# A change to a kernel

A Trainium2 kernel in Tile for eight cores. Each change is traced through the code before it is run; then its result is given, and at the end why.

## The reference

~~~python
import numpy as np
import jax
import jax.numpy as jnp
def _softmax(x, axis=-1):
    return jax.nn.softmax(x, axis=axis)
def _gelu(x):
    return jax.nn.gelu(x, approximate=True)
def _silu(x):
    return jax.nn.silu(x)
def _sigmoid(x):
    return jax.nn.sigmoid(x)
def _layernorm(x, axis=-1, eps=1e-05):
    m = jnp.mean(x, axis=axis, keepdims=True)
    v = jnp.var(x, axis=axis, keepdims=True)
    return (x - m) / jnp.sqrt(v + eps)
def _scatter_add(tgt, idx, src, axis=0):
    return tgt.at[idx].add(src)
def _segment_sum(src, seg, n):
    return jax.ops.segment_sum(src, seg, n)
kernel_name = 'mk_flamingo_gated_d1_seqx_r2_df3764'
def setup_float32(seed: int=0):
    np.random.seed(seed)
    _w = jnp.asarray
    def _rec_inputs():
        import jax
        import jax.numpy as jnp
        _rk = jax.random.key(0)
        x = 7.22e-05 + 1 * jax.random.normal(jax.random.fold_in(_rk, 1), (16, 256, 512), jnp.float32)
        _lenS = 256 - jax.random.randint(jax.random.fold_in(_rk, 7), (16,), 0, max(1, 256 // 4) + 1, jnp.int32)
        _lenS2 = 256 - jax.random.randint(jax.random.fold_in(_rk, 8), (16,), 0, max(1, 256 // 4) + 1, jnp.int32)
        _ctx_1024P = jax.random.normal(jax.random.fold_in(_rk, 11), (16, 16, 512), jnp.float32)
        _ctx_1024c = jax.random.dirichlet(jax.random.fold_in(_rk, 511), 0.3 * jnp.ones((16,), jnp.float32), (16, 256))
        _ctx_1024t = jnp.einsum('bsk,bkd->bsd', _ctx_1024c, _ctx_1024P)
        _ctx_1024t = _ctx_1024t * jax.lax.rsqrt(jnp.mean(jnp.square(_ctx_1024t)) + 1e-12) * 0.953939
        ctx_1024 = 4.13588e-05 + 0.999923 * (_ctx_1024t + 0.3 * jax.random.normal(jax.random.fold_in(_rk, 611), (16, 256, 512), jnp.float32))
        _g = jax.random.normal(jax.random.fold_in(_rk, 9001), (2, 1), jnp.float32)
        _g = jnp.sign(_g) * jnp.maximum(jnp.abs(_g), 1.0) + (_g == 0) * 1.0
        g_xattn = _g[0]
        g_ffn = _g[1]
        return (x, ctx_1024, g_xattn, g_ffn)
    x, ctx_1024, g_xattn, g_ffn = _rec_inputs()
    def _L0_xattn_setup():
        import jax, jax.numpy as jnp
        import numpy as np
        EMBED_DIM = 512
        B, QL, KL = (4, 1024, 1024)
        key = jax.random.key(0)
        k1, k2, k3, k4 = jax.random.split(key, 4)
        hidden_states = jax.random.normal(k1, (B, QL, EMBED_DIM), dtype=jnp.float32)
        decoder_hidden_states = jax.random.normal(k2, (B, KL, EMBED_DIM), dtype=jnp.float32)
        Wq = jax.random.normal(k3, (EMBED_DIM, EMBED_DIM), dtype=jnp.float32) * (1.0 / np.sqrt(EMBED_DIM))
        Wkv = jax.random.normal(k4, (EMBED_DIM, 2 * EMBED_DIM), dtype=jnp.float32) * (1.0 / np.sqrt(EMBED_DIM))
        return {'hidden_states': hidden_states, 'decoder_hidden_states': decoder_hidden_states, 'Wq': Wq, 'Wkv': Wkv}
    _L0_xattn_all = _L0_xattn_setup()
    _L0_xattn_in = {k: v for k, v in _L0_xattn_all.items() if k in ('Wq', 'Wkv')}
    del _L0_xattn_all
    def _L0_ffn_setup():
        import jax, jax.numpy as jnp
        import numpy as np
        K = 2
        key = jax.random.key(0)
        ks = jax.random.split(key, 9)
        B, S, D, O, E = (4, 512, 512, 512, 8)
        sc = 0.02
        return {'x': jax.random.normal(ks[0], (B, S, D), dtype=jnp.float32), 'gate_w': jax.random.normal(ks[1], (D, E), dtype=jnp.float32) * sc, 'gate_b': jax.random.normal(ks[2], (E,), dtype=jnp.float32) * sc, 'w1': jax.random.normal(ks[3], (E, D, O), dtype=jnp.float32) * sc, 'b1': jax.random.normal(ks[4], (E, O), dtype=jnp.float32) * sc, 'w2': jax.random.normal(ks[5], (E, O, O), dtype=jnp.float32) * sc, 'b2': jax.random.normal(ks[6], (E, O), dtype=jnp.float32) * sc, 'w3': jax.random.normal(ks[7], (E, O, O), dtype=jnp.float32) * sc, 'b3': jax.random.normal(ks[8], (E, O), dtype=jnp.float32) * sc}
    _L0_ffn_all = _L0_ffn_setup()
    _L0_ffn_in = {k: v for k, v in _L0_ffn_all.items() if k in ('gate_w', 'gate_b', 'w1', 'b1', 'w2', 'b2', 'w3', 'b3')}
    del _L0_ffn_all
    return {'x': x, 'ctx_1024': ctx_1024, 'g_xattn': g_xattn, 'g_ffn': g_ffn, 'L0_xattn_Wq': _L0_xattn_in['Wq'], 'L0_xattn_Wkv': _L0_xattn_in['Wkv'], 'L0_ffn_gate_w': _L0_ffn_in['gate_w'], 'L0_ffn_gate_b': _L0_ffn_in['gate_b'], 'L0_ffn_w1': _L0_ffn_in['w1'], 'L0_ffn_b1': _L0_ffn_in['b1'], 'L0_ffn_w2': _L0_ffn_in['w2'], 'L0_ffn_b2': _L0_ffn_in['b2'], 'L0_ffn_w3': _L0_ffn_in['w3'], 'L0_ffn_b3': _L0_ffn_in['b3']}
def reference_float32(x, ctx_1024, g_xattn, g_ffn, L0_xattn_Wq, L0_xattn_Wkv, L0_ffn_gate_w, L0_ffn_gate_b, L0_ffn_w1, L0_ffn_b1, L0_ffn_w2, L0_ffn_b2, L0_ffn_w3, L0_ffn_b3):
    import jax
    import jax.numpy as jnp
    def _L0_xattn_ref(hidden_states, decoder_hidden_states, Wq, Wkv):
        import jax, jax.numpy as jnp
        import numpy as np
        EMBED_DIM = 512
        B, QL, KL = (4, 1024, 1024)
        d = Wq.shape[0]
        scale = 1.0 / np.sqrt(d)
        query = hidden_states @ Wq
        kv = decoder_hidden_states @ Wkv
        key, value = jnp.split(kv, 2, axis=-1)
        scores = jnp.einsum('bqd,bkd->bqk', query, key) * scale
        w = jax.nn.softmax(scores, axis=-1)
        return jnp.einsum('bqk,bkd->bqd', w, value)
    def _L0_ffn_ref(x, gate_w, gate_b, w1, b1, w2, b2, w3, b3):
        import jax, jax.numpy as jnp
        import numpy as np
        K = 2
        E = gate_w.shape[-1]
        logits = jnp.einsum('bsd,de->bse', x, gate_w) + gate_b
        probs = jax.nn.softmax(logits, axis=1)
        vals, idx = jax.lax.top_k(probs, K)
        h = jax.nn.relu(jnp.einsum('bsd,edo->ebso', x, w1) + b1[:, None, None, :])
        h = jax.nn.relu(jnp.einsum('ebso,eop->ebsp', h, w2) + b2[:, None, None, :])
        y = jax.nn.relu(jnp.einsum('ebso,eop->ebsp', h, w3) + b3[:, None, None, :])
        onehot = jax.nn.one_hot(idx, E, dtype=x.dtype)
        w_tok = jnp.einsum('bske,bsk->bse', onehot, vals)
        ind = onehot.max(axis=2)
        v = jnp.einsum('ebso,bse->eo', y, w_tok)
        out = jnp.einsum('bse,eo->bso', ind, v)
        return out
    x = x + jnp.tanh(g_xattn[0]) * _L0_xattn_ref(_layernorm(x, axis=-1), ctx_1024, L0_xattn_Wq, L0_xattn_Wkv)
    x = x + jnp.tanh(g_ffn[0]) * _L0_ffn_ref(_layernorm(x, axis=-1), L0_ffn_gate_w, L0_ffn_gate_b, L0_ffn_w1, L0_ffn_b1, L0_ffn_w2, L0_ffn_b2, L0_ffn_w3, L0_ffn_b3)
    return x
_drawn_inputs = setup_float32
def setup_float32(seed=0):
    import zlib
    import numpy as np
    out = dict(_drawn_inputs(seed))
    spreads = {}
    factors = {'L0_ffn_gate_b': 64.0, 'L0_ffn_w1': 3.963, 'L0_ffn_b1': 8.0, 'L0_ffn_b2': 3.525}
    for name, (base, spread) in spreads.items():
        noise = np.random.default_rng([zlib.crc32(name.encode()), seed]).standard_normal(out[name].shape)
        drawn = base * np.exp(spread * noise) if base else spread * noise
        out[name] = jnp.asarray(drawn.astype(out[name].dtype))
    for name, factor in factors.items():
        out[name] = (out[name] * factor).astype(out[name].dtype)
    return out
def setup_inputs():
    return {k: jnp.asarray(v).astype(jnp.bfloat16) for k, v in setup_float32(0).items()}
def reference(**inputs):
    out = reference_float32(**{k: v.astype(jnp.float32) for k, v in inputs.items()})
    return jax.tree.map(lambda v: v.astype(jnp.bfloat16), out)
~~~

## The kernel

This version passes the check below.

~~~python
from contextlib import ExitStack
from concourse import mybir
import concourse.bass as bass
from concourse.masks import make_identity
F32 = mybir.dt.float32
I32 = mybir.dt.int32
BF = mybir.dt.bfloat16
FH = mybir.dt.float16
AF = mybir.ActivationFunctionType
OP = mybir.AluOpType
AX = mybir.AxisListType
ET = mybir.EngineType
E = 8
SL = 56
BLK = 5 * SL
NCOL = 296
XC = 128
DC = 8 * SL
ALL = [list(range(8))]
def input_shard_spec():
    r = ("core_a", "core_b", "hbm")
    return {"x": (r, None, None), "ctx_1024": (r, None, None)}
def kernel(tc, ins, outs):
    nc = tc.nc
    out = outs[0][:].flatten_outer_dims()
    x = ins["x"][:].flatten_outer_dims()
    ctx = ins["ctx_1024"][:].flatten_outer_dims()
    scale = 512 ** -0.5
    with ExitStack() as st:
        cst = st.enter_context(tc.tile_pool(name="cst", bufs=1))
        sm = st.enter_context(tc.tile_pool(name="sm", bufs=4))
        ps = st.enter_context(tc.tile_pool(name="ps", bufs=1, space=bass.MemoryType.PSUM))
        def T(shape, dt, name):
            return cst.tile(shape, dt, name=name)
        def pmm(name="mm"):
            return ps.tile([128, 512], F32, tag="mm", name=name, bufs=5)
        def ptp(shape, dt):
            return ps.tile(shape, dt, tag="tp", name="tp", bufs=3)
        xs = T([128, 4, 512], BF, "xs")
        cs = T([128, 4, 512], BF, "cs")
        wq = T([128, 4, 512], BF, "wq")
        wkv = T([128, 4, 1024], BF, "wkv")
        gw = T([128, 4, 8], BF, "gw")
        g2 = T([128, 2], BF, "g2")
        brow = T([12, 128], BF, "brow")
        wkvd = ins["L0_xattn_Wkv"][:].rearrange("(c p) d -> p c d", p=128)
        def rows(t, b):
            return t[256 * b : 256 * b + 256, :].rearrange("(c p) d -> p c d", p=128)
        nc.sync.dma_start(out=xs[:, 0:2, :], in_=rows(x, 0))
        nc.scalar.dma_start(out=cs[:, 0:2, :], in_=rows(ctx, 0))
        nc.sync.dma_start(out=wkv[:, :, 0:256], in_=wkvd[:, :, 0:256])
        nc.sync.dma_start(out=wkv[:, :, 256:512], in_=wkvd[:, :, 256:512])
        nc.sync.dma_start(out=wq[:], in_=ins["L0_xattn_Wq"][:].rearrange("(c p) d -> p c d", p=128))
        for i, n in enumerate(("g_xattn", "g_ffn")):
            nc.scalar.dma_start(out=g2[:, i : i + 1], in_=ins[n][:].unsqueeze(0).to_broadcast([128, 1]))
        nc.sync.dma_start(out=xs[:, 2:4, :], in_=rows(x, 1))
        nc.sync.dma_start(out=wkv[:, :, 512:1024], in_=wkvd[:, :, 512:1024])
        nc.sync.dma_start(out=cs[:, 2:4, :], in_=rows(ctx, 1))
        nc.sync.dma_start(out=gw[:], in_=ins["L0_ffn_gate_w"][:].rearrange("(c p) e -> p c e", p=128))
        pid = nc.sync.partition_id()
        for i, n in enumerate(("L0_ffn_b1", "L0_ffn_b2", "L0_ffn_b3")):
            nc.sync.dma_start(out=brow[4 * i : 4 * i + 4, :], in_=ins[n][:][bass.ds(pid, 1), :].rearrange("e (c p) -> (e c) p", p=128))
        W = {}
        for l in (1, 2, 3):
            W[l] = T([128, 4, 512], BF, f"w{l}")
            nc.sync.dma_start(out=W[l][:], in_=ins[f"L0_ffn_w{l}"][:][bass.ds(pid, 1), :, :].rearrange("e (c p) d -> p (e c) d", p=128))
        st.enter_context(tc.manual_schedule(engines={ET.PE, ET.Activation, ET.DVE, ET.Pool}))
        idf = T([128, 128], F32, "idf")
        idb = T([128, 128], BF, "idb")
        idh = T([128, 128], FH, "idh")
        mhalf = T([128, 2], F32, "mhalf")
        nc.vector.memset(mhalf[:], -0.5)
        zero = T([128, 512], BF, "zero")
        nc.vector.memset(zero[:], 0.0)
        make_identity(nc, idf[:])
        nc.vector.tensor_copy(out=idb[:], in_=idf[:])
        nc.vector.tensor_copy(out=idh[:], in_=idf[:])
        warm = T([128, 2], F32, "warm")
        ones = T([128, 128], FH, "ones")
        half = T([128, 128], BF, "half")
        nc.vector.memset(ones[:], 1.0)
        nc.vector.memset(half[:], 0.5)
        upper = T([128, 128], BF, "upper")
        nc.gpsimd.affine_select(out=upper[:], in_=ones[:], pattern=[[1, 128]], compare_op=OP.is_gt, fill=0.0, base=0, channel_multiplier=-1)
        nc.gpsimd.affine_select(out=upper[:], in_=upper[:], pattern=[[1, 128]], compare_op=OP.not_equal, fill=-1024.0, base=0, channel_multiplier=-1)
        iota = T([128, SL], FH, "iota")
        nc.gpsimd.iota(iota[:], pattern=[[1, SL]], base=-1024, channel_multiplier=0, allow_small_or_imprecise_dtypes=True)
        tg = T([128, 2], F32, "tg")
        m8 = [T([128, 2, 8], F32, f"m8{b}") for b in range(2)]
        dense, send, recv, every = [], [], [], []
        for b in range(2):
            send.append(send[0] if b else [T([128, 8, 5, SL], BF, f"send{j}") for j in range(2)])
            recv.append([T([128, 8, 5, SL], BF, f"recv{b}{j}") for j in range(2)])
            every.append(T([128, 8, 2, 512], BF, f"every{b}"))
            dense.append([T([128, 5, DC], BF, f"dense{b}{j}") for j in range(2)])
        cnts = [T([128, 2, 8], I32, f"cnts{b}") for b in range(2)]
        rcnt = [T([128, 8, 2], I32, f"rcnt{b}") for b in range(2)]
        one8 = T([1, 8], F32, "one8")
        nc.vector.memset(one8[:], 1.0)
        indp = T([128, 4, 32], BF, "indp")
        vrep = T([128, 4, 4, 32], F32, "vrep")
        indT = T([128, 4, 128], BF, "indT")
        indall = T([128, 8, 4, 128], BF, "indall")
        vacc = T([128, 4, 5], F32, "vacc")
        wall = T([128, 8, 4], FH, "wall")
        wsend = T([128, 8, 4], FH, "wsend")
        over = T([1, 8], F32, "over")
        limit = T([1, 2, 8], F32, "limit")
        nc.vector.memset(vacc[:, :, 4:5], 0.0)
        nc.vector.memset(limit[:, :, 0:4], SL / 2)
        nc.vector.memset(limit[:, 0, 4:8], NCOL / 2)
        nc.vector.memset(limit[:, 1, 4:8], (NCOL + XC) / 2)
        vown = T([128, 4], F32, "vown")
        vall = [T([128, 8, 2], F32, f"vall{hf}") for hf in range(2)]
        wsum = T([128, 4], F32, "wsum")
        bias = T([128, 3, 4], F32, "bias")
        nb3 = T([128, 4], F32, "nb3")
        h = T([128, 4, 512], FH, "h")
        hT = T([128, 4, 512], FH, "hT")
        cT = T([128, 4, 512], BF, "cT")
        qT = T([128, 4, 512], FH, "qT")
        kT = T([128, 4, 512], FH, "kT")
        v = T([128, 4, 512], FH, "v")
        P = T([128, 4, 256], FH, "P")
        PT = T([128, 2, 2, 256], FH, "PT")
        dg = T([128, 4, 128], FH, "dg")
        x1b = T([128, 4, 512], BF, "x1b")
        h2 = T([128, 4, 512], FH, "h2")
        h2T = T([128, 4, 512], FH, "h2T")
        ind = T([128, 4, 8], BF, "ind")
        hs = [[[T([128, 4, NCOL], BF, f"h{l}{j}{b}") for j in range(2)] for b in range(l + 1)] for l in range(2)]
        wtok = T([128, 4, 8], FH, "wtok")
        cc = st.enter_context(tc.collective(
            replica_groups=ALL, sems=12, stream="all",
            shared_outs=[t[:] for t in (*recv[0], *recv[1], *every, *rcnt, indall, wall, *vall)]))
        def bcast(i, dst, src, **pat):
            inc = cc.remote_dma_broadcast_einops(dst, src, remote_sem=cc.sems[i], **pat)
            cc.wait_inc(cc.sems[i], inc, acquire=[dst])
        def mmgroup(out, pairs):
            for i, (l, r) in enumerate(pairs):
                nc.tensor.matmul(out, lhsT=l, rhs=r, start=(i == 0), stop=(i == len(pairs) - 1))
        def stats(srcs, between=None):
            st6 = sm.tile([128, 2, 6], F32, tag="st6", name="st6")
            mv = sm.tile([128, 2, 2], F32, tag="mv", name="mv")
            rs = sm.tile([128, 2], F32, tag="rs", name="rs")
            for j in range(2):
                nc.vector.bn_stats(out=st6[:, j, :], in_=srcs[j])
                if j == 0 and between:
                    between()
            for j in range(2):
                nc.vector.bn_aggr(out=mv[:, j, :], in_=st6[:, j, :])
            nc.vector.tensor_scalar(out=rs[:], in0=mv[:, :, 1], scalar1=1e-5, scalar2=None, op0=OP.add)
            nc.gpsimd.tensor_tensor(out=rs[:], in0=rs[:], in1=mhalf[:], op=OP.pow)
            return mv, rs
        def normalize(dst, src, mv, rs, j):
            nc.vector.tensor_scalar(out=dst, in0=src, scalar1=mv[:, j, 0:1], scalar2=rs[:, j : j + 1], op0=OP.subtract, op1=OP.mult)
        def transpose4(src, dst, c, ident, dt, copy):
            pt = ptp([128, 4, 128], dt)
            for k in range(4):
                nc.tensor.transpose(pt[:, k, :], src[:, c, 128 * k : 128 * k + 128], ident[:])
            copy(out=dst[:, :, 128 * c : 128 * c + 128], in_=pt[:])
        def trC(c):
            transpose4(cs, cT, c, idb, BF, nc.vector.tensor_copy if c == 1 else nc.scalar.copy)
        def trC_mm(c):
            pt = ptp([128, 4, 128], BF)
            for k in range(4):
                nc.tensor.transpose(pt[:, k, :], cs[:, c, 128 * k : 128 * k + 128], idb[:])
            return pt
        def stats1(b, between=None):
            return stats([xs[:, 2 * b + j, :] for j in range(2)], between)
        def norm1(b, mv, rs):
            for j in range(2):
                normalize(h[:, 2 * b + j, :], xs[:, 2 * b + j, :], mv, rs, j)
        def trH(c):
            transpose4(h, hT, c, idh, FH, nc.vector.tensor_copy)
        def proj_mm(w, src, b, o2, js=(0, 1), p=None):
            p = p or pmm()
            for j in js:
                o = 128 * (2 * o2 + j)
                mmgroup(p[:, 256 * j : 256 * j + 256], [(w[:, k, o : o + 128], src[:, k, 256 * b : 256 * b + 256]) for k in range(4)])
            return p
        def proj_out(p, dst, b, o2, copy, **kw):
            copy(out=dst[:, 2 * o2 : 2 * o2 + 2, 256 * b : 256 * b + 256], in_=p[:].rearrange("p (j t) -> p j t", j=2), **kw)
        def proj(w, src, dst, b, o2, copy, **kw):
            proj_out(proj_mm(w, src, b, o2), dst, b, o2, copy, **kw)
        def K(b, o2):
            proj(wkv, cT, kT, b, o2, nc.scalar.copy)
        def Q(b, o2, dve):
            if dve:
                proj(wq, hT, qT, b, o2, lambda out, in_: nc.vector.tensor_scalar_mul(out=out, in0=in_, scalar1=scale))
            else:
                proj(wq, hT, qT, b, o2, nc.scalar.mul, mul=scale)
        def Q1(b, p):
            t = slice(256 * b, 256 * b + 256)
            nc.scalar.mul(out=qT[:, 2, t], in_=p[:, 0:256], mul=scale)
            nc.vector.tensor_scalar_mul(out=qT[:, 3, t], in0=p[:, 256:512], scalar1=scale)
        def SC(b):
            ps = [pmm("sc") for _ in range(2)]
            for o2 in range(2):
                for j in range(2):
                    q = 2 * b + j
                    for o in (2 * o2, 2 * o2 + 1):
                        nc.tensor.matmul(ps[j][:, 0:256], lhsT=qT[:, o, 128 * q : 128 * q + 128], rhs=kT[:, o, 256 * b : 256 * b + 256], start=(o == 0), stop=(o == 3))
            return ps
        def smax(b, ps):
            nmx = sm.tile([128, 2], F32, tag="nmx", name="nmx")
            for j in range(2):
                nc.vector.reduce_max(out=nmx[:, j : j + 1], in_=ps[j][:, 0:256], axis=AX.X, negate=True)
            return nmx
        def softmax(b, ps, nmx):
            for j in range(2):
                rsum = sm.tile([128, 1], F32, tag="rsum", name="rsum")
                nc.scalar.activation(out=P[:, 2 * b + j, :], in_=ps[j][:, 0:256], func=AF.Exp, bias=nmx[:, j : j + 1], scale=1.0, accum_out=rsum[:])
                nc.vector.reciprocal(out=rsum[:], in_=rsum[:])
                nc.vector.tensor_scalar(out=dg[:, 2 * b + j, :], in0=idh[:], scalar1=rsum[:], scalar2=tg[:, 0:1], op0=OP.mult, op1=OP.mult)
        def V(c):
            p = pmm("pv")
            mmgroup(p[:], [(cT[:, k, 128 * c : 128 * c + 128], wkv[:, k, 512:1024]) for k in range(4)])
            nc.scalar.copy(out=v[:, c, :], in_=p[:])
        def PTr(b):
            pt = ptp([128, 2, 2, 128], F32)
            for j in range(2):
                for k in range(2):
                    nc.tensor.matmul(pt[:, k, j, :], lhsT=P[:, 2 * b + j, 128 * k : 128 * k + 128], rhs=dg[:, 2 * b + j, :], start=True, stop=True)
            copy0 = nc.scalar.copy if b else nc.vector.tensor_copy
            copy0(out=PT[:, b, 0], in_=pt[:, 0].rearrange("p j q -> p (j q)"))
            nc.vector.tensor_copy(out=PT[:, b, 1], in_=pt[:, 1].rearrange("p j q -> p (j q)"))
        def PV0(b):
            pas = []
            for j in range(2):
                pa = pmm("pa")
                nc.tensor.matmul(pa[:], lhsT=idb[:], rhs=xs[:, 2 * b + j, :], start=True, stop=False)
                pas.append(pa)
            return pas
        def PV(b, pas):
            for j in range(2):
                for k in range(2):
                    nc.tensor.matmul(pas[j][:], lhsT=PT[:, b, k, 128 * j : 128 * j + 128], rhs=v[:, 2 * b + k, :], start=False, stop=(k == 1))
        def warmup(n):
            pw = pmm("pw")
            for _ in range(n):
                nc.tensor.matmul(pw[:], lhsT=zero[:, 0:128], rhs=zero[:], start=True, stop=True)
        def ln2(b, pas):
            mv, rs = stats([p[:] for p in pas])
            normalize(h2[:, 2 * b, :], pas[0][:], mv, rs, 0)
            if b == 0:
                nm = sm.tile([128, 1], F32, tag="nm", name="nm")
                nc.gpsimd.tensor_scalar(out=nm[:], in0=mv[:, 1, 0:1], scalar1=rs[:, 1:2], scalar2=-1.0, op0=OP.mult, op1=OP.mult)
                nc.scalar.activation(out=h2[:, 2 * b + 1, :], in_=pas[1][:], func=AF.Identity, bias=nm[:], scale=rs[:, 1:2])
            else:
                normalize(h2[:, 2 * b + 1, :], pas[1][:], mv, rs, 1)
        def x1copy(b, pas):
            for j in range(2):
                nc.scalar.copy(out=x1b[:, 2 * b + j, :], in_=pas[j][:])
        def trH2(b, j):
            transpose4(h2, h2T, 2 * b + j, idh, FH, nc.vector.tensor_copy if b or j else nc.scalar.copy)
        def LG(b):
            lg = pmm("lg")
            mmgroup(lg[0:8, 0:256], [(gw[:, k, :], h2T[:, k, 256 * b : 256 * b + 256]) for k in range(4)])
            lmx = sm.tile([8, 1], F32, tag="lmx", name="lmx")
            ls = sm.tile([8, 1], F32, tag="ls", name="ls")
            pr = sm.tile([8, 256], F32, tag="pr", name="pr", bufs=2)
            nc.vector.reduce_max(out=lmx[:], in_=lg[0:8, 0:256], axis=AX.X, negate=True)
            nc.scalar.activation(out=pr[:], in_=lg[0:8, 0:256], func=AF.Exp, bias=lmx[:], scale=1.0, accum_out=ls[:])
            return pr, ls
        def D8(pr, ls):
            d8 = sm.tile([8, 8], F32, tag="d8", name="d8")
            nc.vector.reciprocal(out=ls[:], in_=ls[:])
            nc.vector.tensor_scalar_mul(out=d8[:], in0=idf[0:8, 0:8], scalar1=ls[:])
            return pr, d8
        def PR(b, pr, d8):
            pp = ptp([128, 2, 8], F32)
            for j in range(2):
                nc.tensor.matmul(pp[:, j, :], lhsT=pr[:, 128 * j : 128 * j + 128], rhs=d8[:], start=True, stop=True)
            prt = sm.tile([128, 2, 8], F32, tag="prt", name="prt")
            sel = sm.tile([128, 2, 8], F32, tag="selm", name="selm")
            nc.vector.tensor_copy(out=prt[:], in_=pp[:])
            for j in range(2):
                nc.vector.max(out=m8[b][:, j, :], in_=prt[:, j, :])
            nc.vector.memset(m8[b][:, :, 2:8], -1.0)
            for j in range(2):
                nc.vector.match_replace(out=sel[:, j, :], in_to_replace=m8[b][:, j, :], in_values=prt[:, j, :], imm_value=-2.0)
            ib = ind[:, 2 * b : 2 * b + 2, :]
            nc.vector.tensor_scalar(out=ib, in0=sel[:], scalar1=-1.5, scalar2=None, op0=OP.is_lt)
            return prt
        def POS(b, prt):
            ib = ind[:, 2 * b : 2 * b + 2, :]
            pc = ptp([128, 2, 2, 8], F32)
            nc.tensor.matmul(pc[:, 0], lhsT=upper[:], rhs=ib, start=True, stop=True)
            nc.tensor.matmul(pc[:, 1], lhsT=half[:], rhs=ib, start=True, stop=True)
            Ss = []
            for j in range(2):
                S = sm.tile([128, 8, SL], FH, tag="S", name="S", bufs=2)
                nc.vector.tensor_tensor(out=S[:], in0=iota[:].unsqueeze(1).to_broadcast([128, 8, SL]), in1=pc[:, 0, j, :].unsqueeze(2).to_broadcast([128, 8, SL]), op=OP.is_equal)
                Ss.append(S)
                if j == 0:
                    nc.vector.tensor_scalar(out=cnts[b][:], in0=pc[:, 1], scalar1=0.25, scalar2=None, op0=OP.add)
                    nc.vector.tensor_tensor(out=wtok[:, 2 * b : 2 * b + 2, :], in0=prt[:], in1=ib, op=OP.mult)
            bcast(b, rcnt[b][:], cnts[b][:], rearrange="R p c S -> S p R c")
            nc.gpsimd.tensor_copy(out=indp[:, 2 * b : 2 * b + 2, 0:8], in_=ib)
            nc.gpsimd.tensor_copy(out=wsend[:, :, 2 * b : 2 * b + 2], in_=wtok[:, 2 * b : 2 * b + 2, :].rearrange("p c e -> p e c"))
            return Ss
        def SEL(b, j, S):
            c = 2 * b + j
            for k in range(5):
                p = pmm("sel")
                if k < 4:
                    nc.tensor.matmul(p[:, 0 : 8 * SL], lhsT=h2[:, c, 128 * k : 128 * k + 128], rhs=S[:], start=True, stop=True)
                else:
                    for e in range(8):
                        nc.tensor.matmul(p[:, SL * e : SL * e + SL], lhsT=wtok[:, c, e : e + 1].to_broadcast([128, 128]), rhs=S[:, e, :], start=True, stop=True)
                (nc.vector.tensor_copy if k % 2 else nc.scalar.copy)(out=send[b][j][:, :, k, :], in_=p[:, 0 : 8 * SL].rearrange("p (e s) -> p e s", e=8))
        def SEND(b, j):
            fl = lambda t: t[:].rearrange("p r k s -> p r (k s)")
            bcast(2 + 2 * b + j, fl(recv[b][j]), fl(send[b][j]), rearrange="R p S f -> S p R f")
        def X1(b):
            bcast(6 + b, every[b][:].rearrange("p r c d -> p r (c d)"), x1b[:, 2 * b : 2 * b + 2, :].rearrange("p c d -> p (c d)"), repeat="R p f -> S p R f")
        def offsets(b):
            offs = []
            for j in range(2):
                inc = sm.tile([1, 8], F32, tag="inc", name="inc")
                off = sm.tile([1, 8], I32, tag="off", name="off")
                rc = rcnt[b][0:1, :, j]
                nc.vector.tensor_tensor_scan(out=inc[:], data0=one8[:], data1=rc, initial=0.0, op0=OP.mult, op1=OP.add)
                nc.vector.memset(off[:, 0:1], 0)
                nc.vector.tensor_scalar(out=off[:, 1:8], in0=inc[:, 0:7], scalar1=2.0, scalar2=float(DC - SL), op0=OP.mult, op1=OP.min)
                offs.append((off, inc))
            return offs
        def overflow(b, offs):
            for j, (_, inc) in enumerate(offs):
                i = 2 * b + j
                nc.vector.reduce_max(out=over[:, i : i + 1], in_=rcnt[b][0:1, :, j], axis=AX.X)
                nc.vector.tensor_copy(out=over[:, 4 + i : 5 + i], in_=inc[:, 7:8])
        def compact(b, j, offs):
            et = ((ET.Pool, ET.Activation), (ET.DVE, ET.Pool))[b][j]
            copy = ((nc.gpsimd.tensor_copy, nc.scalar.copy), (nc.vector.tensor_copy, nc.gpsimd.tensor_copy))[b][j]
            _, rg = nc.values_load_multi_w_load_instructions(offs[j][0][:], engines=[et], min_val=0, max_val=DC - SL, skip_runtime_bounds_check_because="clipped to DC - SL")
            for r in range(8):
                dst = dense[b][j][:, :, 0:SL] if r == 0 else dense[b][j][:, :, bass.ds(rg[r], SL)]
                copy(out=dst, in_=recv[b][j][:, r])
        def layer(b, l, j, os=range(4)):
            src = (dense[b][j], hs[0][0][j])[l]
            for o in os:
                p = pmm("ff")
                mmgroup(p[:, 0:NCOL], [(W[l + 1][:, k, 128 * o : 128 * o + 128], src[:, k, 0:NCOL]) for k in range(4)])
                nc.scalar.activation(out=hs[l][b * l][j][:, o, :], in_=p[:, 0:NCOL], func=AF.Relu, bias=bias[:, l, o : o + 1], scale=1.0)
        def layer3(b, j, os=range(4)):
            for o in os:
                p = pmm("ff")
                mmgroup(p[:, 0:NCOL], [(W[3][:, k, 128 * o : 128 * o + 128], hs[1][b][j][:, k, 0:NCOL]) for k in range(4)])
                junk = sm.tile([128, NCOL], BF, tag="junk", name="junk")
                nc.vector.scalar_tensor_tensor(out=junk[:], in0=p[:, 0:NCOL], scalar=nb3[:, o : o + 1], in1=dense[b][j][:, 4, 0:NCOL], op0=OP.max, op1=OP.mult, accum_out=vacc[:, o, 2 * b + j : 2 * b + j + 1])
        def long_lists():
            xw = T([128, 1], F32, "xw")
            xall = wkv[:].rearrange("p c d -> p (c d)")[:, 0 : 20 * XC].rearrange("p (k n s) -> p k n s", k=5, n=4)
            for b in range(2):
                for j in range(2):
                    nc.scalar.copy(out=xall[:, :, 2 * b + j], in_=dense[b][j][:, :, NCOL : NCOL + XC])
            xall = xall.rearrange("p k n s -> p k (n s)")
            for l, (src, dst) in enumerate(((xall, cT), (cT, cs), (cs, None))):
                for o in range(4):
                    p = ptp([128, 512], F32)
                    mmgroup(p[:], [(W[l + 1][:, k, 128 * o : 128 * o + 128], src[:, k, :]) for k in range(4)])
                    if l < 2:
                        nc.scalar.activation(out=dst[:, o, :], in_=p[:], func=AF.Relu, bias=bias[:, l, o : o + 1], scale=1.0)
                    else:
                        nc.vector.scalar_tensor_tensor(out=qT[:, 0, :], in0=p[:], scalar=nb3[:, o : o + 1], in1=xall[:, 4, :], op0=OP.max, op1=OP.mult, accum_out=vacc[:, o, 4:5])
            nc.vector.reduce_sum(out=xw[:], in_=xall[:, 4, :], axis=AX.X)
            nc.vector.tensor_add(out=wst[:], in0=wst[:], in1=xw[:])
        def dense_path():
            for b in range(2):
                for j in range(2):
                    nc.vector.memset(dense[b][j][:, 4, :], 0.0)
            nc.vector.memset(vacc[:], 0.0)
            nc.vector.memset(wst[:], 0.0)
            vs = T([128, 4], F32, "vs")
            ws = T([128, 1], F32, "ws")
            vt = T([128, 4], F32, "vt")
            wt = T([128, 1], F32, "wt")
            wc = T([128, 4], FH, "wc")
            nc.vector.memset(vs[:], 0.0)
            nc.vector.memset(ws[:], 0.0)
            with tc.For_i(0, 8) as r:
                nc.vector.tensor_copy(out=wc[:].unsqueeze(1), in_=wall[:, bass.ds(r, 1), :])
                for b in range(2):
                    nc.vector.tensor_copy(out=xs[:, 2 * b : 2 * b + 2, :].unsqueeze(1), in_=every[b][:, bass.ds(r, 1)])
                for b in range(2):
                    norm1(b, *stats1(b))
                for c in range(4):
                    trH(c)
                p = ptp([128, 512], F32)
                for c in range(4):
                    nc.tensor.matmul(p[:, 128 * c : 128 * c + 128], lhsT=wc[:, c : c + 1].to_broadcast([128, 128]), rhs=idh[:], start=True, stop=True)
                wr = kT[:, 0, :]
                nc.vector.tensor_copy(out=wr, in_=p[:])
                for l, (src, dst) in enumerate(((hT, cT), (cT, cs), (cs, None))):
                    for o in range(4):
                        p = ptp([128, 512], F32)
                        mmgroup(p[:], [(W[l + 1][:, k, 128 * o : 128 * o + 128], src[:, k, :]) for k in range(4)])
                        if l < 2:
                            nc.scalar.activation(out=dst[:, o, :], in_=p[:], func=AF.Relu, bias=bias[:, l, o : o + 1], scale=1.0)
                        else:
                            nc.vector.scalar_tensor_tensor(out=qT[:, 0, :], in0=p[:], scalar=nb3[:, o : o + 1], in1=wr, op0=OP.max, op1=OP.mult, accum_out=vt[:, o : o + 1])
                nc.vector.reduce_sum(out=wt[:], in_=wr, axis=AX.X)
                nc.vector.tensor_add(out=vs[:], in0=vs[:], in1=vt[:])
                nc.vector.tensor_add(out=ws[:], in0=ws[:], in1=wt[:])
            nc.vector.scalar_tensor_tensor(out=vacc[:, :, 4], in0=bias[:, 2, :], scalar=ws[:], in1=vs[:], op0=OP.mult, op1=OP.add)
        def weights(b):
            for j in range(2):
                nc.vector.reduce_sum(out=wsum[:, 2 * b + j : 2 * b + j + 1], in_=dense[b][j][:, 4, 0:NCOL], axis=AX.X)
        nc.scalar.activation(out=warm[:], in_=mhalf[:], func=AF.Exp)
        warmup(7)
        trC(0)
        l0 = stats1(0)
        trC(1)
        K(0, 0)
        norm1(0, *l0)
        trH(0)
        trH(1)
        K(0, 1)
        l1 = stats1(1)
        Q(0, 0, True)
        nc.scalar.activation(out=tg[:], in_=g2[:], func=AF.Tanh)
        Q1(0, proj_mm(wq, hT, 0, 1))
        nc.gpsimd.memset(indp[:], 0.0)
        for j in range(2):
            nc.gpsimd.memset(dense[0][j][:], 0.0)
        sc0 = SC(0)
        m0 = smax(0, sc0)
        softmax(0, sc0, m0)
        V(0)
        V(1)
        t2 = trC_mm(2)
        PTr(0)
        nc.scalar.copy(out=cT[:, :, 256:384], in_=t2[:])
        trC(3)
        pa0 = PV0(0)
        norm1(1, *l1)
        PV(0, pa0)
        K(1, 0)
        ln2(0, pa0)
        K(1, 1)
        nc.gpsimd.memset(vrep[:], 0.0)
        nc.gpsimd.memset(indT[:], 0.0)
        for j in range(2):
            nc.gpsimd.memset(dense[1][j][:], 0.0)
        trH(2)
        trH2(0, 0)
        trH2(0, 1)
        trH(3)
        x1copy(0, pa0)
        lg0 = LG(0)
        V(2)
        bT = ptp([128, 12], BF)
        nc.tensor.transpose(bT[:], brow[:], idb[0:12, 0:12])
        lg0 = D8(*lg0)
        prt0 = PR(0, *lg0)
        Q(1, 0, False)
        S0 = POS(0, prt0)
        q11 = proj_mm(wq, hT, 1, 1, (0,))
        SEL(0, 0, S0[0])
        SEND(0, 0)
        proj_mm(wq, hT, 1, 1, (1,), q11)
        Q1(1, q11)
        SEL(0, 1, S0[1])
        SEND(0, 1)
        X1(0)
        off0 = offsets(0)
        sc1 = SC(1)
        m1 = smax(1, sc1)
        softmax(1, sc1, m1)
        V(3)
        nc.scalar.copy(out=bias[:].rearrange("p l c -> p (l c)"), in_=bT[:])
        nc.scalar.mul(out=nb3[:], in_=bT[:, 8:12], mul=-1.0)
        PTr(1)
        pa1 = PV0(1)
        PV(1, pa1)
        warmup(2)
        compact(0, 0, off0)
        ln2(1, pa1)
        compact(0, 1, off0)
        layer(0, 0, 0)
        trH2(1, 0)
        layer(0, 0, 1, (0,))
        trH2(1, 1)
        layer(0, 0, 1, (1,))
        lg1 = LG(1)
        lg1 = D8(*lg1)
        layer(0, 0, 1, (2, 3))
        layer(0, 1, 0, (0,))
        x1copy(1, pa1)
        prt1 = PR(1, *lg1)
        layer(0, 1, 0, (1, 2))
        S1 = POS(1, prt1)
        layer(0, 1, 0, (3,))
        SEL(1, 0, S1[0])
        SEND(1, 0)
        SEL(1, 1, S1[1])
        SEND(1, 1)
        bcast(11, wall[:], wsend[:], rearrange="R p S f -> S p R f")
        X1(1)
        layer(0, 1, 1)
        off1 = offsets(1)
        compact(1, 1, off1)
        compact(1, 0, off1)
        pit = ptp([128, 128], BF)
        nc.tensor.transpose(pit[:], indp[:].rearrange("p c e -> p (c e)"), idb[:])
        for c in range(4):
            rw = slice(32 * c, 32 * c + 32)
            nc.vector.tensor_copy(out=indT[rw, c, :], in_=pit[rw, :])
        bcast(8, indall[:].rearrange("p r c t -> p r (c t)"), indT[:].rearrange("p c t -> p (c t)"), repeat="R p f -> S p R f")
        layer3(0, 0, (0, 1))
        layer3(0, 1, (0, 1))
        overflow(0, off0)
        overflow(1, off1)
        weights(0)
        weights(1)
        flag = sm.tile([1, 2], I32, tag="flag", name="flag")
        exceed = sm.tile([1, 2, 8], F32, tag="exceed", name="exceed")
        nc.vector.tensor_tensor(out=exceed[:], in0=over[:].unsqueeze(1).to_broadcast([1, 2, 8]), in1=limit[:], op=OP.is_gt)
        nc.vector.reduce_max(out=flag[:], in_=exceed[:], axis=AX.X)
        for l in range(2):
            for j in range(2):
                layer(1, l, j)
        wst = sm.tile([128, 1], F32, tag="wst", name="wst")
        nc.vector.reduce_sum(out=wst[:], in_=wsum[:], axis=AX.X)
        def sendv(hf):
            o = slice(2 * hf, 2 * hf + 2)
            nc.vector.reduce_sum(out=vown[:, o], in_=vacc[:, o, :], axis=AX.X)
            nc.vector.scalar_tensor_tensor(out=vown[:, o], in0=bias[:, 2, o], scalar=wst[:], in1=vown[:, o], op0=OP.mult, op1=OP.add)
            bcast((9, 10)[hf], vall[hf][:], vown[:, o], repeat="R p f -> S p R f")
        engines = [ET.PE, ET.Activation, ET.DVE, ET.Pool, ET.SP]
        any_over = nc.values_load(flag[0:1, 0:1], min_val=0, max_val=1, engines=engines)
        with tc.If(any_over > 0, preferred_fallthrough_block=False):
            long_lists()
            chunk_over = nc.values_load(flag[0:1, 1:2], min_val=0, max_val=1, engines=engines)
            with tc.If(chunk_over > 0):
                dense_path()
        for j in range(2):
            layer3(1, j, (0, 1))
        sendv(0)
        vb = T([128, 512], BF, "vb")
        outv = out.rearrange("(r c p) d -> p r c d", r=8, c=4)
        def vcopy(hf):
            nc.vector.tensor_copy(out=vrep[:, 2 * hf : 2 * hf + 2, :, 0:8], in_=vall[hf][:].rearrange("p e o -> p o e").unsqueeze(2).to_broadcast([128, 2, 4, 8]))
        def vrows(hf):
            vp = ptp([128, 256], F32)
            for o in range(2):
                nc.tensor.transpose(vp[:, 128 * o : 128 * o + 128], vrep[:, 2 * hf + o].rearrange("p g e -> p (g e)"), idf[:])
            nc.scalar.activation(out=vb[:, 256 * hf : 256 * hf + 256], in_=vp[:], func=AF.Copy, scale=tg[:, 1:2])
        def xr(hf, c, r):
            return every[c // 2][:, r : r + 2, c % 2, 256 * hf : 256 * hf + 256]
        def rows2(p):
            return p[:].rearrange("p (r d) -> p r d", r=2)
        late = [(b, j, o) for b in range(2) for j in range(2) for o in (2, 3)]
        for n, (b, j, o) in enumerate(late[:6]):
            if n == 4:
                vcopy(0)
            if n == 5:
                vrows(0)
            layer3(b, j, (o,))
        blocks = [t[:, a : a + 2, :].rearrange("p a (b d) -> p (a b) d", d=256) for t in (xs, cs, cT, wq) for a in (0, 2)]
        blocks += [wkv[:, a, :].rearrange("p (b d) -> p b d", d=256) for a in range(4)]
        for hf in range(2):
            for i in range(16):
                if hf == 0 and i in (6, 9):
                    b, j, o = late[4 + i // 3]
                    layer3(b, j, (o,))
                    if i == 9:
                        sendv(1)
                if hf == 0 and i == 13:
                    vcopy(1)
                if hf == 0 and i == 14:
                    vrows(1)
                c, r = divmod(2 * i, 8)
                if i % 2 == 0:
                    ob = blocks[(8 * hf + i // 2) % len(blocks)]
                act = i % 2 == 1
                split = i in ((5, 9, 13), (3, 7, 11))[hf]
                po = pmm("po")
                for j in range(2):
                    if act and not split:
                        nc.tensor.matmul(po[:, 256 * j : 256 * j + 256], lhsT=idb[:], rhs=xr(hf, c, r)[:, j], start=True, stop=False)
                    nc.tensor.matmul(po[:, 256 * j : 256 * j + 256], lhsT=indall[:, r + j, c, :], rhs=vb[:, 256 * hf : 256 * hf + 256], start=split or not act, stop=True)
                o2 = ob[:, r % 4 : r % 4 + 2, :]
                if split:
                    add = sm.tile([128, 512], F32, tag="add", name="add", bufs=3)
                    nc.scalar.copy(out=add[:], in_=po[:])
                    nc.gpsimd.tensor_tensor(out=o2, in0=rows2(add), in1=xr(hf, c, r), op=OP.add)
                elif act:
                    nc.scalar.copy(out=o2, in_=rows2(po))
                else:
                    nc.vector.tensor_tensor(out=o2, in0=rows2(po), in1=xr(hf, c, r), op=OP.add)
                d = slice(256 * hf, 256 * hf + 256)
                if hf == 0 and i < 6:
                    nc.sync.dma_start(out=outv[:, r : r + 2, c, d], in_=o2)
                elif i % 2:
                    nc.sync.dma_start(out=outv[:, r - 2 : r + 2, c, d], in_=ob)
~~~

## The check

Each version is built for the chip and then run in the instruction-level simulator with its race detector on. The run must end, and the outputs must be finite and agree with the reference within bounds. A version can fail by a data race, a semaphore race, a deadlock, NaN or inf, wrong values, a read of memory that it has not written, or a refusal by the build. The simulator fills memory that was never written with NaN and refuses most reads of bytes that still belong to an earlier tile. Tile gives a tile its slot at its first write; tiles of one tag take their slots in the order in which the code first writes them, while other ready work may be reordered; a deadlock over slots is found when the kernel is built.

## Change 1, to the kernel above

~~~diff
--- before.py
+++ after.py
@@ -561,38 +561,35 @@
             layer3(b, j, (o,))
         blocks = [t[:, a : a + 2, :].rearrange("p a (b d) -> p (a b) d", d=256) for t in (xs, cs, cT, wq) for a in (0, 2)]
         blocks += [wkv[:, a, :].rearrange("p (b d) -> p b d", d=256) for a in range(4)]
-        for hf in range(2):
-            for i in range(16):
-                if hf == 0 and i in (6, 9):
-                    b, j, o = late[4 + i // 3]
-                    layer3(b, j, (o,))
-                    if i == 9:
-                        sendv(1)
-                if hf == 0 and i == 13:
-                    vcopy(1)
-                if hf == 0 and i == 14:
-                    vrows(1)
-                c, r = divmod(2 * i, 8)
-                if i % 2 == 0:
-                    ob = blocks[(8 * hf + i // 2) % len(blocks)]
-                act = i % 2 == 1
-                split = i in ((5, 9, 13), (3, 7, 11))[hf]
-                po = pmm("po")
-                for j in range(2):
-                    if act and not split:
-                        nc.tensor.matmul(po[:, 256 * j : 256 * j + 256], lhsT=idb[:], rhs=xr(hf, c, r)[:, j], start=True, stop=False)
-                    nc.tensor.matmul(po[:, 256 * j : 256 * j + 256], lhsT=indall[:, r + j, c, :], rhs=vb[:, 256 * hf : 256 * hf + 256], start=split or not act, stop=True)
-                o2 = ob[:, r % 4 : r % 4 + 2, :]
-                if split:
-                    add = sm.tile([128, 512], F32, tag="add", name="add", bufs=3)
-                    nc.scalar.copy(out=add[:], in_=po[:])
-                    nc.gpsimd.tensor_tensor(out=o2, in0=rows2(add), in1=xr(hf, c, r), op=OP.add)
-                elif act:
-                    nc.scalar.copy(out=o2, in_=rows2(po))
-                else:
-                    nc.vector.tensor_tensor(out=o2, in0=rows2(po), in1=xr(hf, c, r), op=OP.add)
-                d = slice(256 * hf, 256 * hf + 256)
-                if hf == 0 and i < 6:
-                    nc.sync.dma_start(out=outv[:, r : r + 2, c, d], in_=o2)
-                elif i % 2:
-                    nc.sync.dma_start(out=outv[:, r - 2 : r + 2, c, d], in_=ob)
+        kinds = "PDPDDPDADPADDDPADDADDDAPADDDDADD"
+        order = (1, 3, 0, 4, 2, 6, 7, 5, 8, 10, 11, 9, 12, 13, 15, 14, 16, 17, 18, 19, 20, 22, 21, 24, 25, 26, 23, 27, 29, 28, 30, 31)
+        stores = []
+        for n, kind in enumerate(kinds):
+            hf, i = divmod(n, 16)
+            if n in (4, 7):
+                b, j, o = late[6 + (n == 7)]
+                layer3(b, j, (o,))
+                if n == 7:
+                    sendv(1)
+            if n == 12:
+                vcopy(1)
+            if n == 15:
+                vrows(1)
+            c, r = divmod(2 * i, 8)
+            o2 = blocks[n // 2 % len(blocks)][:, 2 * (n % 2) : 2 * (n % 2) + 2, :]
+            po = pmm("po")
+            for j in range(2):
+                if kind == "A":
+                    nc.tensor.matmul(po[:, 256 * j : 256 * j + 256], lhsT=idb[:], rhs=xr(hf, c, r)[:, j], start=True, stop=False)
+                nc.tensor.matmul(po[:, 256 * j : 256 * j + 256], lhsT=indall[:, r + j, c, :], rhs=vb[:, 256 * hf : 256 * hf + 256], start=kind != "A", stop=True)
+            if kind == "P":
+                add = sm.tile([128, 512], F32, tag="add", name="add", bufs=3)
+                nc.scalar.copy(out=add[:], in_=po[:])
+                nc.gpsimd.tensor_tensor(out=o2, in0=rows2(add), in1=xr(hf, c, r), op=OP.add)
+            elif kind == "A":
+                nc.scalar.copy(out=o2, in_=rows2(po))
+            else:
+                nc.vector.tensor_tensor(out=o2, in0=rows2(po), in1=xr(hf, c, r), op=OP.add)
+            stores.append((outv[:, r : r + 2, c, 256 * hf : 256 * hf + 256], o2))
+        for n in order:
+            nc.sync.dma_start(out=stores[n][0], in_=stores[n][1])
~~~

### Trace

1. The diff, hunk by hunk.
- The loops `for hf` / `for i` become one loop over 32 entries of `kinds`, with `hf, i = divmod(n, 16)`.
- The last two layer 3 columns move to n = 4 and 7 (from 6 and 9); `sendv(1)` moves to n = 7, `vcopy(1)` to 12, `vrows(1)` to 15. These touch `vacc`, `vown`, `vall[1]`, `cc.sems[10]`, `vrep`, `vb` and tags `mm` and `tp`.
- The staging slice becomes `blocks[n // 2 % len(blocks)][:, 2 * (n % 2) : 2 * (n % 2) + 2, :]`.
- Letters P, D and A choose the evacuation path; tag `mm`, tag `add` (3 bufs).
- Stores are collected in `stores` and issued after the loop in `order`, 32 DMAs on `nc.sync`, each for one slice.

2. Lengths. `kinds` splits into PDPDDPDA, DPADDDPA, DDADDDAP, ADDDDADD: 32 letters. `order` lists each of 0 to 31 once: 1,3,0,4,2,6,7,5 / 8,10,11,9,12,13,15,14 / 16–20,22,21 / 24,25,26,23,27,29,28,30,31. No store is missing or doubled, and `stores[n]` indexes within 32. Destinations `outv[:, r : r + 2, c, 256 * hf : ...]` are disjoint: n=0 gives c=0, r=0; n=3 gives c=0, r=6; n=15 gives c=3, r=6; n=16 returns to c=0, r=0 with columns 256–511. The whole output is covered.

3. Layer 3 and the second half of `v`. `late` has 8 entries and the earlier loop consumes `late[:6]`. `late[6 + (n == 7)]` is `late[6]` at n=4 and `late[7]` at n=7, so (1,1,2) and (1,1,3). `sendv(1)` follows the second in the same branch, after all `vacc[:, 2:4, :]` columns are written. Does the move of `vcopy(1)` to n=12 come before its data? The `bcast` in `sendv(1)` precedes it in code and waits with `acquire=[dst]`. `vrows(1)` at n=15 writes `vb[:, 256:512]`, and its first reader is the matmul at n=16. Closed.

4. PSUM. At n=7 (A), for each j an identity matmul with `start=True, stop=False` is followed by the `indall` matmul with `start=False` onto the same columns. The j=1 start clears has_written bits for the bank, as the Trainium skill's PSUM page states, but the j=0 group is already finished, and its data stays. For P and D, `start=kind != "A"` is True and one matmul completes each half. The `xr` operand is added later by Pool or DVE. P copies PSUM to `add` with ACT and Pool then reads only SBUF, so Pool never touches PSUM. D reads one PSUM and one SBUF operand on DVE. All legal.

5. Slots. `pmm("po")` takes one of five `mm` slots; each is read by ACT or DVE within its trip. At n=4 and 7 `layer3` takes one more, released by its DVE read. `add` has three slots, used at n = 0, 2, 5, 9, 14, 23, each read by the Pool add that follows. No trip holds a slot while waiting on a later trip, and no slot cycle appears.

6. Staging space. `blocks` has eight views from `xs, cs, cT, wq` (two each) and four from `wkv`: 12. Each is [128, 4, 256], and holds two values of n. Capacity is therefore 24 slices, for 32 results. Trips by hand:
- n=0: `blocks[0][:, 0:2]`; n=1: `blocks[0][:, 2:4]`.
- n=7: 7//2=3, `blocks[3][:, 2:4]`.
- n=23: 23//2=11, `blocks[11][:, 2:4]`, the last fresh slice.
- n=24: 24//2=12, 12 % 12 = 0, `blocks[0][:, 0:2]`, the slice of n=0.
- n=31: 15 % 12 = 3, `blocks[3][:, 2:4]`, the slice of n=7.
So n = 24 to 31 overwrite the results of n = 0 to 7.

7. Are the results of n = 0 to 7 stored before that? Formerly each `nc.sync.dma_start` stood inside the loop, so the store of the first use preceded the second write in code, and the write-after-read dependency held it back. Now the loop body only does `stores.append((outv[...], o2))`, which keeps a view and copies no bytes. The first DMA is issued by `for n in order`, after all 32 trips have recorded their writes. Tile derives dependencies from the accesses in the order the code makes them, so the store of `stores[0]` depends on the latest writer of `blocks[0][:, 0:2]`, the ACT copy of n=24, and follows it.

8. Does free scheduling of SP undo this? `manual_schedule` names PE, Activation, DVE and Pool and not SP, so SP DMAs may be moved among ready work. A store still cannot pass a writer traced before it, since that is a read-after-write dependency. The early `order` entries 1, 3, 0, 4 thus wait for n = 25, 27, 24, 28. This also means no race: writer 24 is ordered after writer 0 as a write-after-write, and the read is ordered after both. No deadlock either, as none of the writers waits on a store.

9. What lands. `stores[0]` targets c=0, r=0..1, columns 0–255. The bytes are those of n=24: hf=1, i=8, c=2, r=0, columns 256–511. `stores[7]` (c=1, r=6..7, hf=0) gets n=31 (c=3, r=6, hf=1). Eight of 32 destinations, a quarter of the output, carry other tokens' and other columns' values. `x` has standard deviation near 1, so the errors are of order 1 on finite numbers. The bytes are initialised and belong to the same live tiles `xs`, `cs`, so neither the NaN fill nor the stale-tile refusal fires.

10. Other new writes. Earlier readers of `xs`, `cs`, `cT`, `wq` and `wkv` (`PV0`, projections, `long_lists`, `dense_path`) precede the loop in code, so Tile orders these writes after them. Nothing fails ahead of the comparison.

11. Weighing. Reordered phases, PSUM groups, slots and engine operands close. The one fault is deferred stores over a 12-block ring that wraps at n=24; it is present on every schedule that respects the traced dependencies. The forecast is a clean build and run, with a quarter of the output duplicated from the last eight slices, caught by the comparison with the reference.

Verdict before the run: it gives wrong values (chance of passing: 3 in 100).

### Result

The version gave wrong values.

~~~text
AssertionError: relative error 5.787769e-01 > 2e-2
assert 0.578776931214345 < 0.02
~~~

## Trying a fix

Steps 6 to 9 found it: 0.578776931214345 against 0.02 fits eight of 32 destinations holding the results of n = 24 to 31. Each store must be recorded before its slice's next writer; issuing every ready prefix of `order` inside the loop does so and keeps both order and staging space.

~~~diff
--- before.py
+++ after.py
@@ -592,4 +592,5 @@
                 nc.vector.tensor_tensor(out=o2, in0=rows2(po), in1=xr(hf, c, r), op=OP.add)
             stores.append((outv[:, r : r + 2, c, 256 * hf : 256 * hf + 256], o2))
-        for n in order:
-            nc.sync.dma_start(out=stores[n][0], in_=stores[n][1])
+            while order and order[0] <= n:
+                m, *order = order
+                nc.sync.dma_start(out=stores[m][0], in_=stores[m][1])
~~~

Stores 1, 3, 0 are issued at trip 3, 4 and 2 at trip 4, 6 at trip 6, 7 and 5 at trip 7, so all eight precede the rewrites from n = 24. All 32 are issued by trip 31. The writers of n = 24 to 31 now wait for stores, but those wait only for writers up to n = 7, so no cycle arises. The remaining risk is a fault elsewhere that the wrong values hid. Chance of passing: 93 in 100.

The patched version passed the check.

The pass confirms that storing inside the loop cures the fault, and the forecast doubt about a hidden second one did not come true; it proves none of the other hunks alone, and the patched version was not run on a chip. "Stores 1, 3, 0 are issued at trip 3" is false for store 1, which `order[0] <= n` issues at trip 1. Only the collecting of all stores until after the loop is given up; `kinds`, `order` and the one-slice DMAs stay.

## Why change 1 failed

The deciding rule comes from the code: a view holds whatever was written last, so a store must be issued before the next write to its slice. In the original kernel, stores inside the loop protected the same 12-block ring.

A chip would store the same wrong values (not run), because the program itself orders the reads after the overwrites.

The trace in hindsight. Steps 6, 7 and 9 decided the case, and they hold.

The first result is consistent with step 8: the run ended without a race or deadlock report, and a wrong-value assertion came instead. The patched version differs from the failing one only in the store loop, and its pass bears out steps 3 to 5 on the moved `vcopy(1)`, the PSUM groups and the slots. No step rested on left-out lines.

To carry over. When stores are deferred or reordered over a reused ring of staging slices, count results against slices, and check that each store is issued in the code before the write that reuses its slice.
